# A change to a kernel

A Trainium2 kernel in raw Bass. Each change is traced through the code before it is run; then its result is given, and at the end why.

## The inputs

From the reference program:

~~~python
kernel_name = 'mk_gnn_ffn_d4_gnn_r16_22e692'
~~~

The reference program's inputs, by name, type and shape:

~~~text
x: float32 [3125, 256]
src: int32 [50000]
dst: int32 [50000]
edge_attr_256: float32 [50000, 256]
L0_gnn_W: float32 [256, 8, 32]
L0_gnn_att_src: float32 [8, 32]
L0_gnn_att_dst: float32 [8, 32]
L0_gnn_bias: float32 [256]
L0_ffn_gate_w: float32 [256, 16]
L0_ffn_gate_b: float32 [16]
L0_ffn_w1: float32 [16, 256, 512]
L0_ffn_b1: float32 [16, 512]
L0_ffn_w2: float32 [16, 512, 256]
L0_ffn_b2: float32 [16, 256]
L0_ffn_gamma: float32 [256]
L0_ffn_beta: float32 [256]
L1_gnn_W: float32 [8, 256, 32]
L1_gnn_a_src: float32 [8, 32]
L1_gnn_a_dst: float32 [8, 32]
L1_ffn_Wr: float32 [256, 8]
L1_ffn_br: float32 [8]
L1_ffn_W1: float32 [8, 256, 512]
L1_ffn_b1: float32 [8, 512]
L1_ffn_W2: float32 [8, 512, 256]
L1_ffn_b2: float32 [8, 256]
L1_ffn_gamma: float32 [256]
L1_ffn_beta: float32 [256]
L2_gnn_W1: float32 [256, 8, 32]
L2_gnn_a_src1: float32 [8, 32]
L2_gnn_a_dst1: float32 [8, 32]
L2_gnn_b1: float32 [256]
L2_gnn_W2: float32 [256, 1, 256]
L2_gnn_a_src2: float32 [1, 256]
L2_gnn_a_dst2: float32 [1, 256]
L2_gnn_b2: float32 [256]
L2_ffn_W_gat: float32 [256, 16]
L2_ffn_att_src: float32 [4, 4]
L2_ffn_att_dst: float32 [4, 4]
L2_ffn_b_gat: float32 [16]
L2_ffn_ln_gamma: float32 [16]
L2_ffn_ln_beta: float32 [16]
L2_ffn_W1: float32 [4, 256, 512]
L2_ffn_b1: float32 [4, 512]
L2_ffn_W2: float32 [4, 512, 256]
L2_ffn_b2: float32 [4, 256]
L2_ffn_edge_index: int32 [2, 65536]
L3_gnn_Wq: float32 [256, 256]
L3_gnn_bq: float32 [256]
L3_gnn_Wk: float32 [256, 256]
L3_gnn_bk: float32 [256]
L3_gnn_Wv: float32 [256, 256]
L3_gnn_bv: float32 [256]
L3_gnn_We: float32 [256, 256]
L3_gnn_Ws: float32 [256, 256]
L3_gnn_bs: float32 [256]
L3_ffn_Wr: float32 [256, 8]
L3_ffn_br: float32 [8]
L3_ffn_W1: float32 [8, 256, 256]
L3_ffn_b1: float32 [8, 256]
L3_ffn_g1: float32 [8, 256]
L3_ffn_be1: float32 [8, 256]
L3_ffn_m1: float32 [8, 256]
L3_ffn_v1: float32 [8, 256]
L3_ffn_W2: float32 [8, 256, 256]
L3_ffn_b2: float32 [8, 256]
L3_ffn_g2: float32 [8, 256]
L3_ffn_be2: float32 [8, 256]
L3_ffn_m2: float32 [8, 256]
L3_ffn_v2: float32 [8, 256]
L3_ffn_Wo: float32 [8, 256, 256]
L3_ffn_bo: float32 [8, 256]
~~~

## The kernel

This version passes the check below. Parts that the changes do not touch are left out, as marked.

~~~python
import math
from contextlib import ExitStack
import numpy as np
import concourse.bass as bass
from concourse import mybir
F32 = mybir.dt.float32
BF16 = mybir.dt.bfloat16
I32 = mybir.dt.int32
U32 = mybir.dt.uint32
ALU = mybir.AluOpType
ACT = mybir.ActivationFunctionType
AX = mybir.AxisListType
P = 128
N_NODES = 3125
D = 256
DC = D // P
NT = -(-N_NODES // P)
NPAD = NT * P
LAST = N_NODES - (NT - 1) * P
N_EDGES = 50000
HEADS = 8
C = D // HEADS
ROW = D + HEADS
STEPS = (N_EDGES + NT * (P - 1)) // P + 1
BATCH = 8
SLOTS = 4
# ... lines 27 to 37 left out
NEG = -1.0e30
UN = 5
assert NT % UN == 0
CK = 16
NCK = STEPS // CK
GR = 4
MOE_E = 16
MOE_R = 4
PIECES = 3
MOE_T = (2 * NPAD + MOE_E * (P - 1)) // P
HC = C + 1
HW = HEADS * HC
RW = HW + HEADS
# ... lines 51 to 60 left out
    def sb(self, name, shape, dt=F32):
        return self.stack.enter_context(self.nc.sbuf_tensor(f"{self.name}_{name}", shape, dt))
    def psum(self, name, shape, dt=F32):
        return self.stack.enter_context(self.nc.psum_tensor(f"{self.name}_{name}", shape, dt))
    def sem(self, name):
        return self.stack.enter_context(self.nc.semaphore(f"{self.name}_{name}"))
class Chain:
    def __init__(self, eng, sem):
        self.eng, self.sem, self.n = eng, sem, 0
# ... lines 70 to 84 left out
def over_partitions(ap, n=P):
    return ap.partition_broadcast(n)
def load_constants(nc, K):
    with Phase(nc, "const") as ph:
        ident_zero, ident_set, iota_set = ph.sem("ident_zero"), ph.sem("ident_set"), ph.sem("iota_set")
# ... lines 90 to 112 left out
def edge_schedule(nc, K, x_in, src, dst):
    G4 = 4
    KP = STEPS // G4
# ... lines 116 to 118 left out
    with Phase(nc, "sched") as ph:
# ... lines 120 to 141 left out
        part = ph.sb("part", [KP, G4, NT])
# ... lines 143 to 150 left out
        rows = ph.sb("rows", [KP, G4, 2, P])
        ids = ph.sb("ids", [KP, G4, P])
        valid = ph.sb("valid", [KP, G4, P])
        rel = ph.sb("rel", [KP, G4, P])
        rel1 = ph.sb("rel1", [KP, G4, P])
        rel_b = ph.sb("rel_b", [KP, G4, P], BF16)
# ... lines 157 to 165 left out
        pads, ld, made, dv, offs, rdy = (ph.sem(s) for s in ("pads", "ld", "made", "dv", "offs", "rdy"))
# ... lines 167 to 176 left out
        with nc.Block() as block:
# ... lines 178 to 235 left out
            def _(dve):
# ... lines 237 to 308 left out
                head = ends[:, 0, 0:STEPS].rearrange("h (c k) -> h c k", k=CK)
# ... lines 310 to 349 left out
def norm_and_transpose(nc, K, name, y, xn, xnT, norm=True):
# ... lines 351 to 354 left out
        stats_done, var_ready, std_ready, dv, xn_ready, turned, kept = (
            ph.sem(s) for s in ("stats_done", "var_ready", "std_ready", "dv", "xn_ready", "turned", "kept"))
# ... lines 357 to 388 left out
class TileNorm:
    def __init__(self, nc, ph, y, xn, xnT, eps, groups, depth, ident):
        self.nc, self.y, self.xn, self.xnT, self.eps, self.groups, self.ident = nc, y, xn, xnT, eps, groups, ident
# ... lines 392 to 394 left out
        self.stats_done, self.var_ready, self.std_ready, self.dv, self.xn_ready, self.turned, self.kept = (
            ph.sem("norm_" + s) for s in ("stats_done", "var_ready", "std_ready", "dv", "xn_ready", "turned", "kept"))
# ... lines 397 to 402 left out
    def rows(self, dve, g):
        ts = self.groups[g]
        at = slice(ts[0], ts[-1] + 1)
# ... lines 406 to 411 left out
    def root(self, act, g):
        at = slice(self.groups[g][0], self.groups[g][-1] + 1)
# ... lines 414 to 426 left out
class Kept:
    def __init__(self, nc, stack):
        def sb(name, shape, dt=F32):
            return stack.enter_context(nc.sbuf_tensor(name, shape, dt))
        self.x = sb("x", [P, NT, D])
        self.ident = sb("ident", [P, P])
        self.ones = sb("ones", [P, P])
        self.col = sb("col", [P, P])
        self.row = sb("row", [P, 1])
# ... lines 436 to 453 left out
        self.rel_rows = nc.dram_tensor("rel_rows", (STEPS, P), BF16, kind="Internal").ap()
def norm_project(nc, K, name, y, xn, xnT, norm, w_view, att, att_heads, h_rows, adp, own):
    with Phase(nc, name) as ph:
# ... lines 457 to 461 left out
        rest = ph.sb("rest", [P, NT, HEADS])
        nt = TileNorm(nc, ph, y, xn, xnT, 1e-5, NORM_GROUPS, AHEAD + 1, K.ident[:])
        ps = [ph.psum(f"ps{u}", [P, D + 2 * HEADS]) for u in range(UN)]
        w_in, w_ready, dv, projected, h_kept, stored, ones_set = (
            ph.sem(s) for s in ("w_in", "w_ready", "dv", "projected", "h_kept", "stored", "ones_set"))
        with nc.Block() as block:
# ... lines 468 to 487 left out
            def _(dve):
# ... lines 489 to 502 left out
                for a in range(2):
                    to = w[:, :, D + a * HEADS:D + (a + 1) * HEADS]
                    frm = red[:, a] if att_heads == HEADS else red[:, a].to_broadcast([P, DC, HEADS])
# ... lines 506 to 536 left out
            def _(act):
# ... lines 538 to 541 left out
                for t in range(NT):
# ... lines 543 to 548 left out
                    nc.scalar.copy(h[:, t, HW:RW + HEADS], ps[t % UN][:, D:D + 2 * HEADS]).then_inc(h_kept, 1)
def w_loads(w_view):
    return sum(len(w_view(c)) for c in range(DC)) + 2
class EdgeTerms:
    PER_CHUNK = 4
    WALKS = 4
    TILES = -(-N_EDGES // P)
    def __init__(self, walk, edge_attr, we, rows):
        own = self.PER_CHUNK * (NCK - 2)
        self.attr, self.we, self.rows = edge_attr, we, rows
        head = 2 if walk < self.WALKS - 1 else 1
        assert (self.WALKS - 1) * (2 + own) + own + 1 == self.TILES
        base = walk * (2 + own)
        self.first = base + (2 if head == 2 else 0)
        start = base if head == 2 else self.TILES - 1
        self.head = (start * P, min((start + head) * P, N_EDGES))
    def edges(self, c):
        start = (self.first + c * self.PER_CHUNK) * P
        return slice(start, start + self.PER_CHUNK * P)
# ... lines 568 to 604 stand in the diff
        z = ph.sb("z", [P, CK, HEADS])
        lg = ph.sb("lg", [P, 2, CK, HEADS])
        ad = ph.sb("ad", [P, CK, HEADS])
        last_max = ph.sb("last_max", [P, 2, CK, HEADS]) if loops else None
        local = ph.sb("local", [P, 2, P])
        placed = ph.sb("placed", [P, CK, 2])
        run = ph.sb("run", [HEADS, 2 * CK])
        top = ph.sb("top", [HEADS, 2, 2 * CK])
        top_c = ph.sb("top_c", [HEADS, 1])
        f = ph.sb("f", [HEADS, 1])
        f_diag = ph.sb("f_diag", [HEADS, HEADS])
        first_hot = ph.sb("first_hot", [HEADS, P])
        spread = ph.sb("spread", [HEADS, 2, CK, HEADS])
        init = ph.sb("init", [P, 2])
        fwd = ph.sb("fwd", [P, P])
        seg_max = ph.sb("seg_max", [P, P])
        x = ph.sb("x", [P, CK, HEADS])
# ... lines 622 to 650 stand in the diff
                for c in range(NCK):
# ... lines 652 to 663 stand in the diff
            @block.sync
            def _(sp):
                def head_view(buf, rows):
# ... lines 667 to 767 stand in the diff
                        nc.vector.tensor_tensor(last_max[:, m], by_edge, bcast(K.last_t[:, bass.ds(c * CK, CK)], HEADS), ALU.mult)
                    nc.vector.tensor_tensor(x[:], lg[:, m], by_edge, ALU.subtract).then_inc(x_made, 1)
                def weigh(c, i, g):
                    if g == 0:
                        dve.wait_ge(p_made, c + 1)
                    dve.wait_ge(summed, c * CK + (GR * g + SUM0 - GR))
                    nc.vector.tensor_tensor(msg[:, g % 2, :, 0:HW].rearrange("p u (h c) -> p u h c", c=HC),
                                            stage[:, i % SL, g * GR:(g + 1) * GR, 0:HW].rearrange("p u (h c) -> p u h c", c=HC),
                                            bcast(ps_p[:, g * GR:(g + 1) * GR, :], HC), ALU.mult).then_inc(msg_built, 1)
                def rescale(c, blk):
                    dve.wait_ge(f_placed, c + 1)
                    dve.wait_ge(added, c * CK + GR)
                    to = acc[:, bass.ds(blk, 1), 0:HW].rearrange("p a (h c) -> p (a h) c", c=HC)
                    nc.vector.scalar_tensor_tensor(to, bcast(ps_f, HC), 1.0, to, ALU.add, ALU.mult).then_inc(scaled, 1)
                def adds(c, g, blks):
                    def add(u):
                        t = g * GR + u
                        if t == 0:
                            dve.wait_ge(scaled, c + 1)
                        dve.wait_ge(summed, c * CK + (t + 1 + SUM0))
                        dve.wait_ge(added, c * CK + (t + GR))
                        to = acc[:, bass.ds(blks[t], 1), :].rearrange("p a d -> p (a d)")
                        nc.vector.tensor_tensor(to, to, ps_sum[u][:], ALU.add).then_inc(added, 1)
                    return add
                def chunk(c, j, i, after):
                    weigh(c, i, 0)
# ... lines 794 to 813 stand in the diff
                nc.vector.memset(acc[:], 0.0).then_inc(cleared, 1)
                dve.wait_ge(cleared, 2)
# ... lines 816 to 830 stand in the diff
                    if not (isinstance(c, int) and c == 0):
                        act.wait_ge(summed, c * CK + (GR * g + GR + SUM0 - CK))
                    for u in range(GR):
                        t = c * CK + (g * GR + u)
                        ins = nc.scalar.activation(hot[:, g, u, :], K.col[:], ACT.Abs, bias=K.nrel_t[:, bass.ds(t, 1)])
                    ins.then_inc(hot_near, 1)
                    act.wait_ge(hot_near, c * NG4 + g + 1)
                    nc.scalar.activation(hot[:, g], hot[:, g], ACT.Relu, bias=K.ones[:, 0:1], scale=-1.0).then_inc(hot_built, 1)
                def last_maxima(c, m, g):
                    if loops:
                        act.wait_ge(summed, c * CK + (GR * g + SUM0 - GR))
                        nc.scalar.copy(msg[:, g % 2, :, HW:MW], last_max[:, m, g * GR:(g + 1) * GR, :]).then_inc(w_placed, 1)
                def rescaling(c, m):
                    act.wait_ge(topc_made, c + 1)
                    nc.scalar.activation(f[:], top_c[:], ACT.Exp, bias=top[:, 1 - m, 2 * CK - 1:2 * CK], scale=-1.0).then_inc(f_made, 1)
                def weights(c):
                    act.wait_ge(x_made, c + 1)
                    nc.scalar.activation(ps_p[:], x[:], ACT.Exp).then_inc(p_made, 1)
                def keep_turned(c, h):
                    act.wait_ge(ea_turned, 2 * c + (2 + h))
# ... lines 851 to 876 stand in the diff
                    ins = nc.scalar.copy(eaT[:, u, :, 0:n], ps_e[:].rearrange("p (u c e) -> p u c e", u=2, c=DC)[:, u, :, 0:n])
                ins.then_inc(eaT_kept, 1)
                act.wait_ge(e_made, 1)
                for u, n in enumerate(head_tiles):
                    ins = nc.scalar.copy(e_s[0:n, 1, u, :], ps_e[0:n, u * D:(u + 1) * D])
                ins.then_inc(e_kept, 1)
                rescaling(0, 0)
                edges_hot(0, 0)
# ... lines 885 to 891 left out
            def _(pe):
                def turn_attr(c, m, h, loaded, tiles=(P, P)):
                    if h == 0:
                        pe.wait_ge(ea_in[m], loaded)
                    if not (isinstance(c, int) and c < 0):
                        pe.wait_ge(e_kept, 2 * c + (1 + h))
# ... lines 898 to 906 left out
                    last.then_inc(e_made, 1)
                def expand(c, m, blks):
                    pe.wait_ge(hotT_built, c + 1)
                    if not (isinstance(c, int) and c == 0):
                        pe.wait_ge(lg_made, c)
                    for u in range(CK):
                        last = nc.tensor.matmul(ps_ad[:, u].rearrange("p j h -> p (j h)"), hotT[:, u * P:(u + 1) * P],
                                                adp[:, bass.ds(blks[u], 1)].rearrange("p a j h -> p (a j h)"), start=True, stop=True)
# ... lines 915 to 921 stand in the diff
                def place_tops(c):
                    pe.wait_ge(tops_spread, c + 1)
                    for n in range(2):
                        last = nc.tensor.matmul(ps_init[:, n:n + 1], spread[:, n].rearrange("h k i -> h (k i)"), K.ones[0:HEADS, 0:1], start=True, stop=True)
                    last.then_inc(inits_made, 1)
                def turn_maxima(c):
                    pe.wait_ge(maxed, c + 1)
                    nc.tensor.transpose(maxT, seg_max[:], K.ident[:]).then_inc(max_turned, 1)
                def place_f(c):
                    pe.wait_ge(diag_made, c + 1)
                    nc.tensor.matmul(ps_f, first_hot[:], f_diag[:], start=True, stop=True).then_inc(f_placed, 1)
                def scatter(c, g, first=0, end=GR):
                    if first == 0:
                        pe.wait_ge(hot_built, c * NG4 + g + 1)
                        if loops:
                            pe.wait_ge(w_placed, c * NG4 + g + 1)
                        pe.wait_ge(msg_built, c * NG4 + g + 1)
                    for u in range(first, end):
                        pe.wait_ge(added, c * CK + (g * GR + u + 1))
# ... lines 941 to 970 stand in the diff
                pe.wait_ge(eaT_kept, 1)
                for u, n in enumerate(head_tiles):
                    for k in range(DC):
                        last = nc.tensor.matmul(ps_e[0:n, u * D:(u + 1) * D], eaT[:, u, k, 0:n], we[:, k, :], start=(k == 0), stop=(k == DC - 1))
# ... lines 975 to 988 stand in the diff
    _, ids = nc.values_load_multi_w_load_instructions(K.blk_row[0:1, bass.ds(c * CK, CK)], engines=(engine,), min_val=0, max_val=NT,
                                                            skip_runtime_bounds_check_because="edge_schedule counts the blocks that a step is past: 0 to NT whatever the edges are")
    return ids
def segment_softmax(nc, K, name, L):
    with Phase(nc, name) as ph:
        lt = ph.sb("lt", [P, RUNE])
        ft = ph.sb("ft", [P, RUNE])
        mask_f = ph.sb("mask_f", [P, RUNE])
# ... lines 997 to 1004 left out
        init = ph.sb("init", [P, 2])
# ... lines 1006 to 1008 left out
        ps_init = ph.psum("ps_init", [P, 2])
        packed, keyin, seg_made, seg_t, segw = (ph.sem(s) for s in ("packed", "keyin", "seg_made", "seg_t", "segw"))
        turned, lt_kept, dv, col_ready, row_ready, carry_ready, init_ready, maxed, turned2, L_less, ex = (
            ph.sem(s) for s in ("turned", "lt_kept", "dv", "col_ready", "row_ready", "carry_ready", "init_ready", "maxed", "turned2", "L_less", "ex"))
        groups = [range(g, min(g + PAIR, RUN)) for g in range(0, RUN, PAIR)]
        by_run = L[:].rearrange("p (k g) h -> p g k h", g=RUN)
        with nc.Block() as block:
            @block.sync
            def _(sp):
                for kk in range(KK):
                    sp.dma_start(keys[kk * HEADS:(kk + 1) * HEADS, :],
                                 over_partitions(K.keys_d[0, kk * RUNE:kk * RUNE + RUNE + 2], HEADS)).then_inc(keyin, 16)
            @block.tensor
            def _(pe):
# ... lines 1023 to 1030 left out
                for a in range(2):
                    if a:
                        pe.wait_ge(segw, 1)
                    nc.tensor.transpose(ps_seg[0:1, :], seg[:, a:a + 1], K.ident[:]).then_inc(seg_t, 1)
# ... lines 1035 to 1060 left out
            def _(dve):
# ... lines 1062 to 1078 left out
                for d in range(2):
                    frm, to, mask = (lt, ft, mask_f) if d == 0 else (ft, lt, mask_r)
# ... lines 1081 to 1102 left out
def aggregate_values(nc, K, name, L, accs, edge_rows):
# ... lines 1104 to 1109 left out
    with Phase(nc, name) as ph:
        stage = ph.sb("stage", [P, SLOTS, BATCH, D])
# ... lines 1112 to 1115 left out
        near, hot_built, weighed, far_weighed, w_placed, summed, zeroed, added = (
            ph.sem(s) for s in ("near", "hot_built", "weighed", "far_weighed", "w_placed", "summed", "zeroed", "added"))
        gathered = [ph.sem(f"gathered{m}") for m in range(SLOTS)]
        with nc.Block() as block:
# ... lines 1120 to 1127 left out
            def _(dve):
                nc.vector.memset(accs[0], 0.0).then_inc(zeroed, 1)
                def weigh(n):
                    dve.wait_ge(gathered[n % SLOTS], 16 * (n // SLOTS + 1))
                    if n >= 2:
                        dve.wait_ge(summed, (n - 2) * BATCH + NEAR)
                    weighted(nc.vector, msg, stage, n, near_part).then_inc(weighed, 1)
                def add(n, ids):
                    for u in range(BATCH):
                        q = n * BATCH + u
                        dve.wait_ge(summed, q + 1)
                        if q == 0:
                            dve.wait_ge(zeroed, 2)
                        if q >= 2:
                            dve.wait_ge(added, q - 1)
                        to = accs[u % 2][:, bass.ds(ids[n % 2 * BATCH + u], 1), :].rearrange("p a d -> p (a d)")
                        nc.vector.tensor_tensor(to, to, ps[u][:], ALU.add).then_inc(added, 1)
# ... lines 1145 to 1193 left out
        dv, inv_made, far = (ph.sem(s) for s in ("dv", "inv_made", "far"))
# ... lines 1195 to 1215 left out
def finish_gat(nc, K, name, acc, eps, bias, out, relu=False, add=True, own_rows=None, own=None):
# ... lines 1217 to 1224 left out
        dv, bias_in, own_in, to_exp, exp_made, inv_made, far = (
            ph.sem(s) for s in ("dv", "bias_in", "own_in", "to_exp", "exp_made", "inv_made", "far"))
# ... lines 1227 to 1301 left out
class Heads:
    def __init__(self, nc, ph, name, loops):
        self.rows = nc.dram_tensor(f"{name}_h_rows", (NPAD, RW), F32, kind="Internal").ap()
        self.adp = ph.sb(f"adp_{name}", [P, NT + 1, PIECES, HEADS], BF16)
        self.own = ph.sb(f"own_{name}", [P, NT, HEADS]) if loops else None
def gat_nodes(nc, K, name, heads, w_view, att, att_heads, src_x, norm=True):
# ... lines 1308 to 1311 left out
def gat_layer(nc, K, name, w_view, att, att_heads, eps, bias, part, relu=False, unused=None):
# ... lines 1313 to 1332 left out
GN = GT * P
HALF = GN // 2
NG = NT // GT
# ... lines 1336 to 1383 left out
        dv, gap_ready, exp_ready = ph.sem("dv"), ph.sem("gap_ready"), ph.sem("exp_ready")
# ... lines 1385 to 1412 left out
        dv, less, ex = ph.sem("dv"), ph.sem("less"), ph.sem("ex")
# ... lines 1414 to 1427 left out
def global_gates(nc, K, name, xnT, wr, br, capacity, gates, picked_w, picked):
    E = 8
    with Phase(nc, name) as ph:
# ... lines 1431 to 1438 left out
        row = ph.sb("row", [1, E + 2])
        ps = ph.psum("ps", [P, 64])
        w_in, dv, feat_ready, made, to_exp, ex, row_ready, spread = (
            ph.sem(n) for n in ("w_in", "dv", "feat_ready", "made", "to_exp", "ex", "row_ready", "spread"))
        with nc.Block() as block:
# ... lines 1444 to 1493 left out
            def _(act):
                for n in range(3):
                    act.wait_ge(to_exp, n + 1)
                    part = r[1][:] if n < 2 else r[1][:, 0:1]
                    nc.scalar.activation(part, part, ACT.Exp).then_inc(ex, 1)
class GatedRows:
    def __init__(self, nc, ph, gates, E, rows, acc, summed):
        self.nc, self.gates, self.E, self.rows, self.acc, self.summed = nc, gates, E, rows, acc, summed
# ... lines 1502 to 1505 left out
    def add(self, dve, r, tile, e):
        dve.wait_ge(self.summed, r + 2)
        row = self.b[:, bass.ds(e, 1), :].rearrange("p a d -> p (a d)")
        self.nc.vector.scalar_tensor_tensor(self.acc[:, tile, :], row, self.gates[:, tile, bass.ds(e, 1)], self.acc[:, tile, :],
                                            ALU.mult, ALU.add).then_inc(self.laid, 1)
        dve.wait_ge(self.laid, r + 1)
# ... lines 1512 to 1537 left out
def experts(nc, K, name, xnT, acc, gates, E, w1, b1, w2, func, F, picked=None, af=None, b2=None):
# ... lines 1539 to 1543 left out
    PER = 2 * NG
# ... lines 1545 to 1552 left out
        claimed, h_made, h_kept, y_done, added, pads_set = (ph.sem(n) for n in ("claimed", "h_made", "h_kept", "y_done", "added", "pads_set"))
# ... lines 1554 to 1664 left out
        both = ph.sb("both", [P, NT, E])
# ... lines 1666 to 1669 left out
        at = ph.sb("at", [P, NT, E])
# ... lines 1671 to 1684 left out
        dv, gap_ready, exp_ready, both_made, counted = (ph.sem(s) for s in ("dv", "gap_ready", "exp_ready", "both_made", "counted"))
# ... lines 1686 to 1759 left out
        sent = [ph.sem(f"sent{g}") for g in range(NT // UN)]
        b_in, turned, kept, made, added = (ph.sem(n) for n in ("b_in", "turned", "kept", "made", "added"))
# ... lines 1762 to 1946 left out
        added = ph.sem("added")
# ... lines 1948 to 2002 left out
        var_ready, std_ready, dv, scaled, rows_made, far, placed, summed = (
            ph.sem(s) for s in ("var_ready", "std_ready", "dv", "scaled", "rows_made", "far", "placed", "summed"))
# ... lines 2005 to 2058 left out
        w_in, made, kept, added = (ph.sem(s) for s in ("w_in", "made", "kept", "added"))
        stored = [ph.sem(f"stored{m}") for m in range(2)]
# ... lines 2061 to 2114 left out
def edge_values(nc, K, name, kv_rows, val_rows, q, L, scale):
    EB = 4
    ES = 2
    UB = 4
# ... lines 2119 to 2122 left out
        rel_b = ph.sb("rel_b", [P, UB, EB * P], BF16)
# ... lines 2124 to 2128 left out
        nrow_made, hot_near, hot_built, q_made, kj_made, v_made, prod_made, red_made, lg_made = (
            ph.sem(s) for s in ("nrow_made", "hot_near", "hot_built", "q_made", "kj_made", "v_made", "prod_made", "red_made", "lg_made"))
        kv_in = [ph.sem(f"kv_in{m}") for m in range(UB)]
        e_in = [ph.sem(f"e_in{m}") for m in range(UB)]
        rel_in = [ph.sem(f"rel_in{m}") for m in range(UB)]
        stored = [ph.sem(f"stored{m}") for m in range(ES)]
# ... lines 2135 to 2158 left out
                def store(n):
                    sp.wait_ge(v_made, n + 1)
                    sp.dma_start(val_rows[n * EB:(n + 1) * EB].rearrange("s p d -> p s d"), vj[:, n % ES]).then_inc(stored[n % ES], 16)
# ... lines 2162 to 2195 left out
                def logits(n):
                    dve.wait_ge(red_made, n + 1)
                    nc.vector.scalar_tensor_tensor(L[:, n * EB:(n + 1) * EB, :], red[:, n % ES], scale, bcast(K.bad_t[:, n * EB:(n + 1) * EB], HEADS),
                                                   ALU.mult, ALU.add).then_inc(lg_made, 1)
# ... lines 2200 to 2224 left out
    PER = 2 * NG
# ... lines 2226 to 2243 left out
        v_in, v_turned, dv, var_ready, std_ready, vec_ready, claimed, h_made, h_kept, y_done, added, pair_set, pads_set, out_stored = (
            ph.sem(n) for n in ("v_in", "v_turned", "dv", "var_ready", "std_ready", "vec_ready", "claimed", "h_made", "h_kept", "y_done", "added", "pair_set",
                                "pads_set", "out_stored"))
# ... lines 2247 to 2370 left out
GH, GE = 4, 4
GV = GH * GE + GH
GTILES = G_EDGES // P
GB = 8
# ... lines 2375 to 2380 left out
        top = keep.sb("top", [P, GH])
# ... lines 2382 to 2390 left out
        top = ph.sb("top", [P, GH])
# ... lines 2392 to 2399 left out
        w_in, w_ready, dv, made, top_ready, turned, diag_ready, spread, nb_ready, stored = (
            ph.sem(s) for s in ("w_in", "w_ready", "dv", "made", "top_ready", "turned", "diag_ready", "spread", "nb_ready", "stored"))
# ... lines 2402 to 2460 left out
def gate_edges(nc, K, name, edge_index, nb, top, src_rows, agg):
# ... lines 2462 to 2464 left out
    HALF = GB // 2
# ... lines 2466 to 2476 left out
        ad = ph.sb("ad", [P, GH, NT])
        lo_b = ph.sb("lo_b", [P, LB, GB * P], BF16)
        hotT = ph.sb("hotT", [P, 3, GB * P])
# ... lines 2480 to 2486 left out
        wide = ph.sb("wide", [P, 2, GB, NT, GV])
# ... lines 2488 to 2492 left out
        e_in, dv, tables, lo_made, lo_turned, loT_made, lo_sent, ad_made, weighed, z_made, p_made, wide_made, summed, loops, total, zm = (
            ph.sem(s) for s in ("e_in", "dv", "tables", "lo_made", "lo_turned", "loT_made", "lo_sent", "ad_made", "weighed", "z_made", "p_made",
                                "wide_made", "summed", "loops", "total", "zm"))
# ... lines 2496 to 2568 left out
                def weigh(n):
                    s = n % 2
                    dve.wait_ge(p_made, n + 1)
                    nc.vector.tensor_tensor(val[s][:, :, 0:W].rearrange("p u (h e) -> p u h e", h=GH),
                                            srow[:, n % 4, :, 0:W].rearrange("p u (h e) -> p u h e", h=GH), bcast(val[s][:, :, W:GV], GE), ALU.mult).then_inc(weighed, 1)
                    dve.wait_ge(weighed, n + 1)
                    dve.wait_ge(summed, 1 + GB * max(n - 1, 0))
                    for u in range(GB):
                        nc.vector.tensor_tensor(wide[:, s, u], bcast(hot_hi[:, n % 3, u, :], GV), val[s][:, u, :].unsqueeze(1).to_broadcast([P, NT, GV]), ALU.mult).then_inc(wide_made, 1)
# ... lines 2578 to 2629 left out
                def expand(n):
                    pe.wait_ge(hotT_made, n + 1)
                    if n >= 2:
                        pe.wait_ge(taken, 2 * (n - 1))
                    for u in range(GB):
                        last = nc.tensor.matmul(ps_d[2 * (n % 2) + u // HALF][:, u % HALF].rearrange("p h t -> p (h t)"), hotT[:, n % 3, u * P:(u + 1) * P],
                                                ad[:].rearrange("p h t -> p (h t)"), start=True, stop=True)
                    last.then_inc(expanded, 1)
# ... lines 2638 to 2658 left out
        lg = ph.sb("lg", [P, NT, 8])
        v_in, dv, var_ready, std_ready = (ph.sem(s) for s in ("v_in", "dv", "var_ready", "std_ready"))
# ... lines 2661 to 2703 left out
        K = Kept(nc, stack)
# ... lines 2705 to 2785 left out
~~~

## The check

Each version is built for the chip and then run in the instruction-level simulator with its race detector on. The run must end, and the outputs must be finite and agree with the reference within bounds. A version can fail by a data race, a semaphore race, a deadlock, NaN or inf, wrong values, a read of memory that it has not written, or a refusal by the build. The simulator fills memory that was never written with NaN and refuses most reads of bytes that still belong to an earlier tile.

## Change 1, to the kernel above

~~~diff
--- before.py
+++ after.py
@@ -568,37 +568,39 @@
 class ZeroRows:
     PIECES = 16
     WIDE = MOE_T * D // PIECES
+    REP, RESTS = 4, 4
     def __init__(self, nc, ph, unused_rows, rest_rows):
         self.nc = nc
-        self.zeros = ph.sb("zeros", [P, self.WIDE])
+        self.zeros = ph.sb("zeros", [P, self.WIDE // self.REP])
         self.set, self.sent = ph.sem("zeros_set"), ph.sem("zeros_sent")
         self.unused = unused_rows.rearrange("r d -> (r d)").rearrange("(n p q) -> n p q", n=self.PIECES, p=P)
-        self.rest = rest_rows.rearrange("r d -> (r d)")
-        self.whole, self.over = divmod(self.rest.shape[0] // P, self.WIDE)
-        self.count = self.PIECES + self.whole + 1
-        assert 0 < self.over
+        per = rest_rows.shape[0] * rest_rows.shape[1] // P
+        parts = next(n for n in range(per // self.zeros.shape[1], per + 1) if per % (self.RESTS * n) == 0 and per // n <= self.zeros.shape[1])
+        self.wide, self.reps = per // parts, parts // self.RESTS
+        self.rest = rest_rows.rearrange("r d -> (r d)").rearrange("(n p q) -> n p q", n=self.RESTS, p=P)
+        self.count = self.PIECES + self.RESTS
     def clear(self, dve):
         self.nc.vector.memset(self.zeros[:], 0.0).then_inc(self.set, 1)
     def send(self, sp, n):
         if n == 0:
             sp.wait_ge(self.set, 1)
         if n < self.PIECES:
-            sp.dma_start(self.unused[n], self.zeros[:]).then_inc(self.sent, 16)
+            sp.dma_start(self.unused[n].rearrange("p (a q) -> p a q", a=self.REP), self.zeros[:].unsqueeze(1).to_broadcast([P, self.REP, self.WIDE // self.REP])).then_inc(self.sent, 16)
         elif n < self.count:
-            at = (n - self.PIECES) * P * self.WIDE
-            wide = self.WIDE if n < self.count - 1 else self.over
-            sp.dma_start(self.rest[at:at + P * wide].rearrange("(p q) -> p q", p=P), self.zeros[:, 0:wide]).then_inc(self.sent, 16)
+            frm = self.zeros[:, 0:self.wide].unsqueeze(1).to_broadcast([P, self.reps, self.wide])
+            sp.dma_start(self.rest[n - self.PIECES].rearrange("p (a q) -> p a q", a=self.reps), frm).then_inc(self.sent, 16)
     def settle(self, sp):
         sp.wait_ge(self.sent, 16 * self.count)
 def gat_edges(nc, K, name, h_rows, adp, acc, loops, part, unused=None):
     MW = HW + (HEADS if loops else 0)
     NG4 = CK // GR
     SUM0 = 16
-    SL, PER = 3, 6
-    assert (NCK - 2) % PER == 0 and PER % SL == 0 and PER % 2 == 0
+    SL, PER = 4, 4
+    REST = 2
+    assert (NCK - REST) % PER == 0 and PER % SL == 0 and PER % 2 == 0
     with Phase(nc, name) as ph:
         stage = ph.sb("stage", [P, SL, CK, RW])
-        rel_b = ph.sb("rel_b", [P, 2, CK * P], BF16)
+        rel_b = ph.sb("rel_b", [P, CK * P], BF16)
         hotT = ph.sb("hotT", [P, CK * P], BF16)
         hot = ph.sb("hot", [P, NG4, GR, P])
         msg = ph.sb("msg", [P, 2, GR, MW])
@@ -622,29 +624,31 @@
         ps_sum = [ph.psum(f"ps_sum{u}", [P, MW]) for u in range(GR)]
         ps_ad = ph.psum("ps_ad", [P, CK, PIECES, HEADS])
         ps_p = ph.psum("ps_p", [P, CK, HEADS])
-        ps_w = ph.psum("ps_w", [P, 2 * P + 2 * CK + 2 + HEADS])
+        ps_w = ph.psum("ps_w", [P, 3 * P + 2 * CK + 2 + HEADS])
         ps_e = ph.psum("ps_e", [P, 2 * D])
         we = ph.sb("we", [P, DC, D])
         ea = ph.sb("ea", [P, 2, EdgeTerms.PER_CHUNK, D])
         eaT = ph.sb("eaT", [P, 2, DC, P])
-        e_s = ph.sb("e_s", [P, 2, EdgeTerms.PER_CHUNK, D])
+        e_s = ph.sb("e_s", [P, 2, EdgeTerms.PER_CHUNK // 2, D])
         head_rows = part.head[1] - part.head[0]
         head_tiles = [P] * (head_rows // P) + ([head_rows % P] if head_rows % P else [])
         NTERM = NCK - 2
         we_in, ea_turned, eaT_kept, e_made, e_kept = (ph.sem(s) for s in ("we_in", "ea_turned", "eaT_kept", "e_made", "e_kept"))
         ea_in = [ph.sem(f"ea_in{m}") for m in range(2)]
         e_stored = [ph.sem(f"e_stored{m}") for m in range(2)]
-        lgT, maxT, ps_ends = ps_w[:, 0:P], ps_w[:, P:2 * P], ps_w[0:HEADS, 2 * P:2 * P + 2 * CK]
-        ps_init, ps_f = ps_w[:, 2 * P + 2 * CK:2 * P + 2 * CK + 2], ps_w[:, 2 * P + 2 * CK + 2:]
+        lgT, maxT, ps_ends = (ps_w[:, 0:P], ps_w[:, P:2 * P]), ps_w[:, 2 * P:3 * P], ps_w[0:HEADS, 3 * P:3 * P + 2 * CK]
+        ps_init, ps_f = ps_w[:, 3 * P + 2 * CK:3 * P + 2 * CK + 2], ps_w[:, 3 * P + 2 * CK + 2:]
         zr = None if unused is None else ZeroRows(nc, ph, unused, K.e_rows[N_EDGES:STEPS * P, :])
         assert zr is None or zr.count <= NCK
-        rel_in = [ph.sem(f"rel_in{m}") for m in range(2)]
+        rel_in = ph.sem("rel_in")
         gathered = [ph.sem(f"gathered{m}") for m in range(SL)]
         (cleared, hotT_built, expanded, lg_made, lg_turned, ends_made, ends_placed, topc_made, tops_spread, f_made, diag_made, f_placed,
-         inits_made, maxed, max_turned, x_made, p_made, scaled, hot_near, hot_built, msg_built, w_placed, summed, added, dv) = (
+         inits_made, maxed, max_turned, x_made, p_made, scaled, hot_near, hot_built, msg_built, w_placed, summed, added,
+         lg_steps, end_steps, top_steps, max_steps) = (
             ph.sem(s) for s in ("cleared", "hotT_built", "expanded", "lg_made", "lg_turned", "ends_made", "ends_placed", "topc_made", "tops_spread",
                                 "f_made", "diag_made", "f_placed", "inits_made", "maxed", "max_turned", "x_made", "p_made", "scaled",
-                                "hot_near", "hot_built", "msg_built", "w_placed", "summed", "added", "dv"))
+                                "hot_near", "hot_built", "msg_built", "w_placed", "summed", "added",
+                                "lg_steps", "end_steps", "top_steps", "max_steps"))
         with nc.Block() as block:
             @block.gpsimd
             def _(pool):
@@ -652,12 +656,6 @@
                     for g in range(NG4):
                         if c >= SL:
                             pool.wait_ge(msg_built, NG4 * (c - SL) + g + 1)
-                            if g == 1:
-                                pool.wait_ge(lg_turned, c - SL + 2)
-                            elif g == 2:
-                                pool.wait_ge(ends_placed, c - SL + 2)
-                            elif g == 3:
-                                pool.wait_ge(inits_made, c - SL + 2)
                         for u in range(g * GR, (g + 1) * GR):
                             nc.gpsimd.indirect_dma_start(out=stage[:, c % SL, u, :], out_offset=None, in_=h_rows,
                                                          in_offset=bass.IndirectOffsetOnAxis(ap=K.src_t[:, c * CK + u:c * CK + u + 1], axis=0)).then_inc(gathered[c % SL], 16)
@@ -667,101 +665,99 @@
                     if len(head_tiles) > 1:
                         return buf[:, 1, 0:len(head_tiles), :], rows.rearrange("(u p) d -> p u d", p=P)
                     return buf[0:head_tiles[0], 1, 0, :], rows
-                def store(c):
-                    sp.wait_ge(e_kept, 2 * c + 3)
+                def store(c, h):
+                    sp.wait_ge(e_kept, 2 * c + (2 + h))
                     if c < 0:
                         frm, to = head_view(e_s, part.rows[part.head[0]:part.head[1], :])
                     else:
-                        frm, to = e_s[:, c % 2], part.rows[part.edges(c), :].rearrange("(u p) d -> p u d", p=P)
-                    sp.dma_start(to, frm).then_inc(e_stored[c % 2], 16)
+                        frm, to = e_s[:, h], part.rows[part.edges(c), :].rearrange("(u p) d -> p u d", p=P)[:, 2 * h:2 * h + 2, :]
+                    sp.dma_start(to, frm).then_inc(e_stored[h], 16)
+                def rel(c):
+                    if c >= 1:
+                        sp.wait_ge(hotT_built, c)
+                    sp.dma_start(rel_b[:], over_partitions(K.rel_rows[c * CK:(c + 1) * CK, :].rearrange("s e -> (s e)"))).then_inc(rel_in, 16)
+                rel(0)
+                sp.dma_start(we[:], part.we.rearrange("(c p) f -> p c f", p=P)).then_inc(we_in, 16)
+                to, frm = head_view(ea, part.attr[part.head[0]:part.head[1], :])
+                sp.dma_start(to, frm).then_inc(ea_in[1], 16)
+                rel(1)
                 for c in range(NCK):
-                    if c >= 2:
-                        sp.wait_ge(hotT_built, c - 1)
-                    sp.dma_start(rel_b[:, c % 2, :], over_partitions(K.rel_rows[c * CK:(c + 1) * CK, :].rearrange("s e -> (s e)"))).then_inc(rel_in[c % 2], 16)
-                    if c == 0:
-                        sp.dma_start(we[:], part.we.rearrange("(c p) f -> p c f", p=P)).then_inc(we_in, 16)
-                        to, frm = head_view(ea, part.attr[part.head[0]:part.head[1], :])
-                        sp.dma_start(to, frm).then_inc(ea_in[1], 16)
+                    if c + 2 < NCK:
+                        rel(c + 2)
                     if c < NTERM:
                         if c >= 1:
                             sp.wait_ge(ea_turned, 2 * c - 1)
                         sp.dma_start(ea[:, c % 2], part.attr[part.edges(c), :].rearrange("(u p) d -> p u d", p=P)).then_inc(ea_in[c % 2], 16)
                     if 1 <= c < 2:
-                        store(-1)
-                    if 3 <= c < NTERM + 3:
-                        store(c - 3)
+                        store(-1, 1)
+                    if c >= 2:
+                        store(c - 2, 0)
+                        store(c - 2, 1)
                     if zr is not None:
                         zr.send(sp, c)
-                for c in range(NCK - 3, NTERM):
-                    store(c)
                 for m in range(2):
-                    sp.wait_ge(e_stored[m], 16 * (NTERM // 2 + 1))
+                    sp.wait_ge(e_stored[m], 16 * (NTERM + 1))
                 if zr is not None:
                     zr.settle(sp)
             @block.vector
             def _(dve):
-                SEG2 = 2
-                STEP = SEG2 + 2 + 2 + 2
                 def nodes_hot(c, j, i):
-                    m = i % 2
-                    dve.wait_ge(rel_in[m], j * (PER // 2 * 16) + (i // 2 * 16 + 16))
+                    dve.wait_ge(rel_in, j * (PER * 16) + (i * 16 + 16))
                     if not (isinstance(c, int) and c == 0):
                         dve.wait_ge(expanded, c)
-                    nc.vector.tensor_scalar(hotT[:], rel_b[:, m, :], K.row[:], None, ALU.is_equal).then_inc(hotT_built, 1)
+                    nc.vector.tensor_scalar(hotT[:], rel_b[:], K.row[:], None, ALU.is_equal).then_inc(hotT_built, 1)
                 def logits(c, j, i):
                     m = i % 2
                     dve.wait_ge(expanded, c + 1)
-                    nc.vector.tensor_reduce(ad[:], ps_ad[:].rearrange("p k j h -> p k h j"), AX.X, ALU.add).then_inc(dv, 1)
+                    nc.vector.tensor_reduce(ad[:], ps_ad[:].rearrange("p k j h -> p k h j"), AX.X, ALU.add).then_inc(lg_steps, 1)
                     dve.wait_ge(gathered[i % SL], j * (PER // SL * 16 * CK) + (i // SL * 16 * CK + 16 * CK))
-                    dve.wait_ge(dv, c * STEP + 1)
-                    nc.vector.tensor_tensor(z[:], stage[:, i % SL, :, HW:RW], ad[:], ALU.add).then_inc(dv, 1)
-                    dve.wait_ge(dv, c * STEP + 2)
+                    dve.wait_ge(lg_steps, c * 2 + 1)
+                    nc.vector.tensor_tensor(z[:], stage[:, i % SL, :, HW:RW], ad[:], ALU.add).then_inc(lg_steps, 1)
+                    dve.wait_ge(lg_steps, c * 2 + 2)
                     nc.vector.scalar_tensor_tensor(lg[:, m], z[:], 0.2, z[:], ALU.mult, ALU.max).then_inc(lg_made, 1)
                 def tile_ends(c, i, add):
                     cut_f, cut_r = (K.cuts[:, bass.ds(c, 1), a, :].rearrange("p c e -> p (c e)") for a in range(2))
                     dve.wait_ge(lg_turned, c + 1)
-                    nc.vector.tensor_tensor_scan(local[:, 1, :], cut_f, lgT, NEG, ALU.add, ALU.max).then_inc(dv, 1)
+                    if not (isinstance(c, int) and c == 0):
+                        dve.wait_ge(inits_made, c)
+                    nc.vector.tensor_tensor_scan(local[:, 1, :], cut_f, lgT[i % 2], NEG, ALU.add, ALU.max).then_inc(end_steps, 1)
                     add(0)
-                    nc.vector.tensor_tensor_scan(local[:, 0, :][:, ::-1], cut_r, lgT[:, ::-1], NEG, ALU.add, ALU.max).then_inc(dv, 1)
+                    nc.vector.tensor_tensor_scan(local[:, 0, :][:, ::-1], cut_r, lgT[i % 2][:, ::-1], NEG, ALU.add, ALU.max).then_inc(end_steps, 1)
                     add(1)
-                    dve.wait_ge(dv, c * STEP + SEG2 + 2)
+                    dve.wait_ge(end_steps, c * 2 + 2)
                     cols = local[:].rearrange("p a e -> p (a e)")[:, 0:2 * P:2 * P - 1]
                     nc.vector.tensor_tensor(placed[:], cols.unsqueeze(1).to_broadcast([P, CK, 2]), bcast(K.of_tile[:], 2), ALU.mult).then_inc(ends_made, 1)
                     add(2)
                     add(3)
-                def tile_tops(c, i, add):
+                def tile_tops(c, i):
                     m = i % 2
                     link_f, link_r = (link[:, bass.ds(c, 1), :].rearrange("p c e -> p (c e)") for link in (K.links_f, K.links_r))
                     before = top[:, 1 - m, 2 * CK - 1:2 * CK]
                     dve.wait_ge(ends_placed, c + 1)
-                    nc.vector.tensor_tensor_scan(run[:], link_f, ps_ends, before, ALU.add, ALU.max).then_inc(dv, 1)
-                    dve.wait_ge(dv, c * STEP + SEG2 + 3)
-                    nc.vector.tensor_tensor_scan(top[:, m, :][:, ::-1], link_r, run[:][:, ::-1], NEG, ALU.add, ALU.max).then_inc(dv, 1)
-                    add(0)
-                    dve.wait_ge(dv, c * STEP + SEG2 + 4)
+                    nc.vector.tensor_tensor_scan(run[:], link_f, ps_ends, before, ALU.add, ALU.max).then_inc(top_steps, 1)
+                    dve.wait_ge(top_steps, c * 2 + 1)
+                    nc.vector.tensor_tensor_scan(top[:, m, :][:, ::-1], link_r, run[:][:, ::-1], NEG, ALU.add, ALU.max).then_inc(top_steps, 1)
+                    dve.wait_ge(top_steps, c * 2 + 2)
                     nc.vector.scalar_tensor_tensor(top_c[:], top[:, m, 0:1], link_f[:, 0:1], before, ALU.add, ALU.max).then_inc(topc_made, 1)
                     by_end = top[:, m, :].rearrange("h (k j) -> h j k", j=2)
                     nc.vector.tensor_tensor(spread[:], bcast(by_end, HEADS), K.head_of[:].unsqueeze(1).to_broadcast([HEADS, 2, CK, HEADS]),
                                             ALU.mult).then_inc(tops_spread, 1)
-                    for u in range(1, GR):
-                        add(u)
-                def edge_maxima(c, i, add):
+                def edge_maxima(c, i):
                     cut_f, cut_r = (K.cuts[:, bass.ds(c, 1), a, :].rearrange("p c e -> p (c e)") for a in range(2))
                     nc.vector.tensor_scalar(first_hot[:], K.col[0:HEADS, :], K.first_rel[:, bass.ds(c, 1)], None, ALU.is_equal)
                     dve.wait_ge(inits_made, c + 1)
-                    nc.vector.tensor_copy(init[:], ps_init).then_inc(dv, 1)
-                    add(0)
-                    dve.wait_ge(dv, c * STEP + SEG2 + 5)
-                    nc.vector.tensor_tensor_scan(fwd[:], cut_f, lgT, init[:, 0:1], ALU.add, ALU.max).then_inc(dv, 1)
-                    add(1)
+                    nc.vector.tensor_copy(init[:], ps_init).then_inc(max_steps, 1)
+                    dve.wait_ge(max_steps, c * 2 + 1)
+                    nc.vector.tensor_tensor_scan(fwd[:], cut_f, lgT[i % 2], init[:, 0:1], ALU.add, ALU.max).then_inc(max_steps, 1)
                     dve.wait_ge(f_made, c + 1)
                     nc.vector.scalar_tensor_tensor(f_diag[:], K.ident[0:HEADS, 0:HEADS], f[:], K.ident[0:HEADS, 0:HEADS], ALU.mult, ALU.subtract).then_inc(diag_made, 1)
-                    dve.wait_ge(dv, c * STEP + SEG2 + 6)
+                    dve.wait_ge(max_steps, c * 2 + 2)
                     nc.vector.tensor_tensor_scan(seg_max[:][:, ::-1], cut_r, fwd[:][:, ::-1], init[:, 1:2], ALU.add, ALU.max).then_inc(maxed, 1)
-                    add(2)
-                    add(3)
-                def exponents(c, i):
+                def exponents(c, i, with_ends):
                     m = i % 2
+                    dve.wait_ge(f_placed, c + 1)
+                    if with_ends:
+                        dve.wait_ge(ends_placed, c + 2)
                     dve.wait_ge(max_turned, c + 1)
                     by_edge = maxT.rearrange("p (k h) -> p k h", h=HEADS)
                     if loops:
@@ -794,20 +790,29 @@
                     blks = block_ids(nc, mybir.EngineType.DVE, K, c)
                     rescale(c, blks[0])
                     if after >= 1:
-                        logits(c + 1, j, i + 1)
-                    for g, step in enumerate((tile_ends, tile_tops, edge_maxima)):
-                        weigh(c, i, g + 1)
-                        if after >= 1:
-                            step(c + 1, i + 1, adds(c, g, blks))
-                        else:
-                            for u in range(GR):
-                                adds(c, g, blks)(u)
+                        tile_tops(c + 1, i + 1)
+                    if after >= 2:
+                        logits(c + 2, j, i + 2)
+                    weigh(c, i, 1)
+                    if after >= 3:
+                        nodes_hot(c + 3, j, i + 3)
+                    for u in range(GR):
+                        adds(c, 0, blks)(u)
+                    weigh(c, i, 2)
+                    if after >= 2:
+                        tile_ends(c + 2, i + 2, adds(c, 1, blks))
+                    else:
+                        for u in range(GR):
+                            adds(c, 1, blks)(u)
                     if after >= 1:
-                        exponents(c + 1, i + 1)
-                    if after >= 2:
-                        nodes_hot(c + 2, j, i + 2)
+                        edge_maxima(c + 1, i + 1)
+                    weigh(c, i, 3)
                     for u in range(GR):
-                        adds(c, GR - 1, blks)(u)
+                        adds(c, 2, blks)(u)
+                    if after >= 1:
+                        exponents(c + 1, i + 1, after >= 2)
+                    for u in range(GR):
+                        adds(c, 3, blks)(u)
                 if zr is not None:
                     zr.clear(dve)
                 nc.vector.memset(top[:], NEG).then_inc(cleared, 1)
@@ -816,15 +821,21 @@
                 dve.sem_inc(added, GR)
                 nodes_hot(0, 0, 0)
                 logits(0, 0, 0)
-                for step in (tile_ends, tile_tops, edge_maxima):
-                    step(0, 0, lambda u: None)
                 nodes_hot(1, 0, 1)
-                exponents(0, 0)
-                with dve.Fori(0, (NCK - 2) // PER) as j:
+                tile_ends(0, 0, lambda u: None)
+                tile_tops(0, 0)
+                logits(1, 0, 1)
+                nodes_hot(2, 0, 2)
+                tile_ends(1, 1, lambda u: None)
+                edge_maxima(0, 0)
+                exponents(0, 0, True)
+                with dve.Fori(0, (NCK - REST) // PER - 1) as j:
                     for i in range(PER):
-                        chunk(j * PER + i, j, i, 2)
-                chunk(NCK - 2, (NCK - 2) // PER, 0, 1)
-                chunk(NCK - 1, (NCK - 2) // PER, 1, 0)
+                        chunk(j * PER + i, j, i, 3)
+                LAST = (NCK - REST) // PER - 1
+                for i in range(PER + REST):
+                    c = LAST * PER + i
+                    chunk(c, LAST, i, min(3, NCK - 1 - c))
             @block.scalar
             def _(act):
                 def edges_hot(c, g):
@@ -851,26 +862,26 @@
                     nc.scalar.copy(eaT[:].rearrange("p u c e -> p (u c e)"), ps_e[:]).then_inc(eaT_kept, 1)
                 def keep_terms(c, m, h, stored):
                     act.wait_ge(e_made, 2 * c + (2 + h))
-                    if h == 0:
-                        act.wait_ge(e_stored[m], stored)
-                    nc.scalar.copy(e_s[:, m, 2 * h:2 * h + 2, :], ps_e[:].rearrange("p (u d) -> p u d", d=D)).then_inc(e_kept, 1)
+                    act.wait_ge(e_stored[h], stored)
+                    nc.scalar.copy(e_s[:, h], ps_e[:].rearrange("p (u d) -> p u d", d=D)).then_inc(e_kept, 1)
                 def chunk(c, m, after, j=None):
                     last_maxima(c, m, 0)
+                    if after:
+                        rescaling(c + 1, 1 - m)
                     for g in range(1, NG4):
                         if j is not None and g == 3:
                             keep_turned(c, 0)
                         edges_hot(c, g)
                         last_maxima(c, m, g)
                     if j is not None:
-                        keep_terms(c, m, 0, j * 16 + 16)
+                        keep_terms(c, m, 0, j * 32 + (16 * m + 16))
                     if after:
-                        rescaling(c + 1, 1 - m)
                         edges_hot(c + 1, 0)
                         if j is not None:
                             keep_turned(c, 1)
                         weights(c + 1)
                     if j is not None:
-                        keep_terms(c, m, 1, None)
+                        keep_terms(c, m, 1, j * 32 + (16 * m + 16))
                 act.sem_inc(e_stored[0], 16)
                 act.wait_ge(ea_turned, 1)
                 for u, n in enumerate(head_tiles):
@@ -915,7 +926,7 @@
                     last.then_inc(expanded, 1)
                 def turn_logits(c, m):
                     pe.wait_ge(lg_made, c + 1)
-                    nc.tensor.transpose(lgT, lg[:, m].rearrange("p k h -> p (k h)"), K.ident[:]).then_inc(lg_turned, 1)
+                    nc.tensor.transpose(lgT[m], lg[:, m].rearrange("p k h -> p (k h)"), K.ident[:]).then_inc(lg_turned, 1)
                 def place_ends(c):
                     pe.wait_ge(ends_made, c + 1)
                     nc.tensor.matmul(ps_ends, K.of_head[:], placed[:].rearrange("p k j -> p (k j)"), start=True, stop=True).then_inc(ends_placed, 1)
@@ -941,30 +952,28 @@
                         nc.tensor.matmul(ps_sum[u][:], hot[:, g, u, :], msg[:, g % 2, u, :], start=True, stop=True).then_inc(summed, 1)
                 def chunk(c, m, after, j=None):
                     scatter(c, 0)
+                    if after >= 2:
+                        turn_logits(c + 2, m)
                     if after >= 1:
-                        turn_logits(c + 1, 1 - m)
+                        place_tops(c + 1)
                     if after >= 2:
                         turn_attr(c, m, 0, j * 16 + 16 * (m + 1))
                     scatter(c, 1)
-                    if after >= 1:
-                        place_ends(c + 1)
+                    if after >= 3:
+                        expand(c + 3, m, block_ids(nc, mybir.EngineType.PE, K, c + 3))
                     if after >= 2:
                         attr_terms(c, 0)
                     scatter(c, 2)
-                    if after >= 1:
-                        place_tops(c + 1)
                     if after >= 2:
                         turn_attr(c, m, 1, None)
-                    scatter(c, 3, 0, GR // 2)
                     if after >= 1:
+                        turn_maxima(c + 1)
                         place_f(c + 1)
-                        turn_maxima(c + 1)
-                    scatter(c, 3, GR // 2)
                     if after >= 2:
-                        blks = block_ids(nc, mybir.EngineType.PE, K, c + 2)
+                        place_ends(c + 2)
+                    scatter(c, 3)
                     if after >= 2:
                         attr_terms(c, 1)
-                        expand(c + 2, m, blks)
                 pe.sem_inc(summed, SUM0)
                 pe.wait_ge(we_in, 16)
                 turn_attr(-1, 1, 0, 16, head_tiles)
@@ -975,14 +984,20 @@
                 last.then_inc(e_made, 1)
                 expand(0, 0, block_ids(nc, mybir.EngineType.PE, K, 0))
                 turn_logits(0, 0)
+                expand(1, 1, block_ids(nc, mybir.EngineType.PE, K, 1))
                 place_ends(0)
+                turn_logits(1, 1)
                 place_tops(0)
+                expand(2, 0, block_ids(nc, mybir.EngineType.PE, K, 2))
+                turn_maxima(0)
                 place_f(0)
-                turn_maxima(0)
-                expand(1, 1, block_ids(nc, mybir.EngineType.PE, K, 1))
-                with pe.Fori(0, NCK // 2 - 1) as j:
+                place_ends(1)
+                with pe.Fori(0, NCK // 2 - 2) as j:
                     for m in range(2):
-                        chunk(j * 2 + m, m, 2, j)
+                        chunk(j * 2 + m, m, 3, j)
+                LAST = NCK // 2 - 2
+                chunk(NCK - 4, 0, 3, LAST)
+                chunk(NCK - 3, 1, 2, LAST)
                 chunk(NCK - 2, 0, 1)
                 chunk(NCK - 1, 1, 0)
 def block_ids(nc, engine, K, c):
~~~

### Trace

1. The diff, in order.
- `ZeroRows`: `zeros` shrinks fourfold; both send sources become stride-0 broadcasts; `count` changes.
- `gat_edges` head: `SL` 3→4, `PER` 6→4, `REST`=2; `stage` gains a slot; `rel_b` has one buffer.
- `ps_w` gains 128 columns for two `lgT`; `e_s` halves; `rel_in` is one semaphore; `dv` splits into four.
- Pool: three waits removed.
- SP: `rel` runs ahead, and `store` is per half.
- DVE, ACT, PE: logits run two chunks ahead, `hotT` three; prologues and tails change.

2. Constants. NT=25, so STEPS = 53175//128+1 = 416, NCK=26, NTERM=24. `(26-2)%4==0` holds. The DVE loop makes 24//4-1 = 5 trips, c=0..19. The tail has `LAST`=5 and c=20..25, with `after` 3,3,3,2,1,0. PE loops 11 trips (c=0..21), then 22 (3), 23 (2), 24 (1), 25 (0). The two agree on every chunk.

3. Do the zero shapes divide? MOE_T=65, so WIDE=1040 and the buffer has 260 columns, 4×260. With e_rows 256 wide, rest is 3248 rows and `per`=6496; n starts at 24. Divisibility by 4n first holds at n=28: wide 232, reps 7, q=1624=7×232. `count`=20≤26, and `settle` waits for 320. The Trainium skill's DMA page allows a source to repeat; each destination element is named once.

4. Space. `stage` +17408 B, `rel_b` -4096, `e_s` -4096, `zeros` -3120 where present: about +6 to +9 KiB. `Kept` and other live buffers are partly left out, so no total can be formed. `ps_w` is 426 fp32 = 1704 B, still inside one 2048 B bank.

5. Gather ring. Chunk c overwrites `stage[c%4]` group g after `msg_built` ≥ 4(c-4)+g+1. The other reader is `z` in logits(c-4), which DVE issues before weigh(c-4,0) on a strict FIFO queue, and whose `lg_made` fed the chain to `p_made`. Thus the removed waits protect no byte. `gathered` for c+2 is j·256+((i+2)//4)·256+256; at i=2 this is (j+2)·256, the right use of slot 0. No later gather on that slot starts before this wait passed.

6. `rel_b` with one buffer: `rel(c)` waits `hotT_built` ≥ c, so nodes_hot(c-1) has read it. DVE waits `rel_in` ≥ 64j+16i+16 with i+3, which is 16(c+4). Only one load is in flight, so partial increments cannot be mistaken. SP reaches `rel(c+3)` in trip c+1, after stores of c-2; those need only work of earlier chunks.

7. Terms. `e_kept` is 1 after the head, 2c+2 after half 0, 2c+3 after half 1, matching `2 * c + (2 + h)`; store(-1,1) waits 1. keep_terms(c,h) waits `e_stored[h]` ≥ 32j+16m+16 = 16(c+1), that is store(c-1,h); c=0 half 0 is met by the pre-increment. SP issues store(c-1,h) in trip c+1, behind `rel(c+3)` (nodes_hot(c+2), DVE chunk c-1) and ea load c+1 (turn_attr(c-1,1)). No cycle. The last trip, c=25, stores chunk 23; both totals are 16·25=400, as waited. Half shapes are [P,2,256] on both sides; the head uses at most two tiles.

8. Can PE write the `ps_w` bank while DVE reads it? In a middle chunk c, DVE reads `ps_f` (rescale), then `ps_ends` (tile_tops(c+1)), then issues logits(c+2). turn_logits(c+2) waits `lg_made` ≥ c+3, so follows both reads. place_tops(c+1) follows it. DVE's next read, in tile_ends(c+2), waits `lg_turned` ≥ c+3 and `inits_made` ≥ c+2, so follows both writes. edge_maxima(c+1) then reads `ps_init` and the other `lgT`. turn_maxima waits `maxed` ≥ c+2, after all those reads; place_f and place_ends(c+2) come behind it. exponents waits `f_placed` c+2, `ends_placed` c+3 and `max_turned` c+2, covering all three writes.

9. The ends of step 8. At c=23, PE places ends(25) and DVE waits for 26. At c=24, `with_ends` is false and PE places none; place_tops(25) waits `tops_spread` 26, after the `ps_ends` read. In the prologue, place_ends(0) waits `ends_made` 1, after both scans; turn_logits(1) waits `lg_made` 2, after tile_tops(0); tile_ends(1) waits `inits_made` 1; exponents(0, True) waits `ends_placed` 2. All bank accesses are ordered.

10. Does the prologue progress? PE: expand 0, turn 0, expand 1 (`hotT_built` 2), ends 0, turn 1, tops 0, expand 2, maxima 0, f 0, ends 1. DVE supplies nodes_hot(1), tile_ends(0), tile_tops(0), logits(1), nodes_hot(2), tile_ends(1), edge_maxima(0) in compatible order. ACT's rescaling(0,0) needs only `topc_made` 1. SP's rel(1) needs nodes_hot(0), rel(2) needs nodes_hot(1). It advances.

11. Steady progress. expand(c+3) stands after scatter(c,1), which needs weigh(c,1) and adds of group 0. Those adds follow nodes_hot(c+3), which needs `expanded` c+3 from PE chunk c-1. turn_attr(c,1) needs keep_terms(c,0), which ACT reaches after last_maxima(c,3), needing scatter(c,1). exponents(c+1) needs PE past scatter(c,2), whose messages come from weigh 2 before. scatter(c,3) needs weigh(c,3), before exponents. ACT's early rescaling(c+1) waits tile_tops(c+1), which depends on chunk c-1 only. No cycle.

12. Shared SBUF. `f`, `top_c` and `top`: edge_maxima(c+1) waits `f_made` c+2 before tile_tops(c+2) rewrites them. `spread`: the prior `inits_made` was waited. `placed`: `ends_placed` c+2 was waited in exponents(c). `f_diag`: `f_placed` c+1 in rescale(c). `seg_max`: `max_turned`. `x`: `p_made` in weigh(c,0). `lg[m]` and `lgT[m]`: last read in chunk c-1 and step 8. `ps_p`: weights(c+1) waits `x_made`, issued after weigh(c,3). `ps_ad`: expand(c+3) waits `lg_made` c+3, so logits(c+2) has finished its read.

13. Split counters: each of `lg_steps`, `end_steps`, `top_steps`, `max_steps` gets exactly two increments per chunk and waits 2c+1 or 2c+2. Their order between functions no longer matters. Every new DVE scan has one PSUM input at most. The ACT loop itself and part of its prologue are left out.

14. Weighing: no printed line leaves an access unordered or a count short. The riskiest access is tile_ends(c+2) reading `lgT` beside place_tops(c+1) in one bank; `dve.wait_ge(inits_made, c)` closes it. The remaining risk is the SBUF total, which the shrunken buffers only partly offset. The forecast is a pass.

Verdict before the run: it passes the check (chance of passing: 83 in 100).

### Result

The version passed the check. It also gave the right result on a Trainium2 chip.

## Why change 1 passed

A near version failed with a data race:

~~~text
PsumBankConflict: PSUM bank conflict (core 0): PE WRITE(l0_edges_ps_w) and the earlier DVE READ(l0_edges_ps_w) both use PSUM bank 6, partitions 0-31, and nothing orders them: the earlier instruction is DVE instruction #199 and engine PE is only synchronized with DVE instructions through #198.
Prior Instruction I-2494 : DVE TensorTensor wait:S[l0_edges_max_turned]>=1 out=[dt.float32@l0_edges_x_set:[[128, 128], [1, 128]]] in=[dt.float32@l0_edges_lg_set:[[256, 128], [1, 128]], dt.float32@l0_edges_ps_w_set+256:[[426, 128], [1, 128]]] op=AluOpType.subtract  update:S[l0_edges_x_made]++1
[cut]
~~~

From that version to this one (the hunks that bear on the fault; 5 others are left out):

~~~diff
--- before.py
+++ after.py
@@ -722,4 +719,6 @@
                     cut_f, cut_r = (K.cuts[:, bass.ds(c, 1), a, :].rearrange("p c e -> p (c e)") for a in range(2))
                     dve.wait_ge(lg_turned, c + 1)
+                    if not (isinstance(c, int) and c == 0):
+                        dve.wait_ge(inits_made, c)
                     nc.vector.tensor_tensor_scan(local[:, 1, :], cut_f, lgT[i % 2], NEG, ALU.add, ALU.max).then_inc(end_steps, 1)
                     add(0)
@@ -755,6 +754,9 @@
                     dve.wait_ge(max_steps, c * 2 + 2)
                     nc.vector.tensor_tensor_scan(seg_max[:][:, ::-1], cut_r, fwd[:][:, ::-1], init[:, 1:2], ALU.add, ALU.max).then_inc(maxed, 1)
-                def exponents(c, i):
+                def exponents(c, i, with_ends):
                     m = i % 2
+                    dve.wait_ge(f_placed, c + 1)
+                    if with_ends:
+                        dve.wait_ge(ends_placed, c + 2)
                     dve.wait_ge(max_turned, c + 1)
                     by_edge = maxT.rearrange("p (k h) -> p k h", h=HEADS)
@@ -819,13 +821,13 @@
                 dve.sem_inc(added, GR)
                 nodes_hot(0, 0, 0)
+                logits(0, 0, 0)
                 nodes_hot(1, 0, 1)
-                logits(0, 0, 0)
                 tile_ends(0, 0, lambda u: None)
                 tile_tops(0, 0)
+                logits(1, 0, 1)
+                nodes_hot(2, 0, 2)
+                tile_ends(1, 1, lambda u: None)
                 edge_maxima(0, 0)
-                nodes_hot(2, 0, 2)
-                logits(1, 0, 1)
-                exponents(0, 0)
-                tile_ends(1, 1, lambda u: None)
+                exponents(0, 0, True)
                 with dve.Fori(0, (NCK - REST) // PER - 1) as j:
                     for i in range(PER):
@@ -985,9 +987,9 @@
                 expand(1, 1, block_ids(nc, mybir.EngineType.PE, K, 1))
                 place_ends(0)
+                turn_logits(1, 1)
                 place_tops(0)
+                expand(2, 0, block_ids(nc, mybir.EngineType.PE, K, 2))
+                turn_maxima(0)
                 place_f(0)
-                turn_maxima(0)
-                turn_logits(1, 1)
-                expand(2, 0, block_ids(nc, mybir.EngineType.PE, K, 2))
                 place_ends(1)
                 with pe.Fori(0, NCK // 2 - 2) as j:
~~~

All the views `lgT`, `maxT`, `ps_ends`, `ps_init` and `ps_f` share one PSUM bank. The PSUM page forbids two engines there at once in one quadrant, and the message applies the same rule. The easiest break is therefore DVE reading `maxT` in `exponents` while PE starts its next write to `ps_w`.

The near version broke there. Its named read, which waits `max_turned` ≥ 1, is the subtract of `exponents(0, 0)`. Its prologue issued `logits(1, 0, 1)` just before that read, and PE ran `turn_logits(1, 1)` after `turn_maxima(0)`. That transpose waits only for `lg_made` ≥ 2. So PE was likely synchronised through the end of `logits(1, 0, 1)` as #198, and not with the read, #199. The message does not print the PE instruction.

Here PE issues `turn_logits(1, 1)` before `place_tops(0)`, and `turn_maxima(0)`, `place_f(0)` and `place_ends(1)` follow. The DVE read comes after all of them, behind `dve.wait_ge(f_placed, c + 1)`, `dve.wait_ge(ends_placed, c + 2)` and `max_turned`. The next PE write to `ps_w`, `turn_logits(2, 0)`, waits `lg_made` ≥ 3, which DVE gives after the read. In the new prologue `dve.wait_ge(inits_made, c)` also keeps `tile_ends(1, 1)` behind `place_tops(0)`.

The trace in hindsight. The forecast was right. Steps 8 and 9 decided it: they follow the shared bank through a middle chunk, the tail and the prologue, and include the waits before `exponents`. Step 14 named a neighbouring pair, `tile_ends` beside `place_tops`, as riskiest; the near run hit the `exponents(0, 0)` read instead, which step 9 closes with `ends_placed` 2.

Step 11 is false in "depends on chunk c-1 only": `weigh(c, i, 0)` and `rescale(c, blks[0])` of chunk c stand ahead of `tile_tops(c + 1, i + 1)` on DVE. Their own waits are met by earlier chunks, so there is still no cycle. Step 12 is false in that `tile_tops(c+2)` rewrites `f`: it writes `top` and `top_c`, and ACT rewrites `f` in `rescaling`, behind the `topc_made` that DVE gives after `edge_maxima(c+1)` has read `f`, so the access is still ordered.

The other counts recompute. Step 4 could not total SBUF, and step 13 left part of ACT unseen; the pass settles that the kernel fits and runs. Step 3 took the `e_rows` width of 256 as given.

To carry over. When a pipeline is reordered around several views of one PSUM bank, check for each read which wait covers every earlier write by the other engine, and which increment, on the read itself or on a later compute instruction of its engine, the other engine's next write waits for. Do this for the prologue separately from the loop.
